# A change to a kernel

A Trainium2 kernel in raw Bass. Each change is traced through the code before it is run; then its result is given, and at the end why.

## The inputs

From the reference program:

~~~python
kernel_name = 'mk_decoder_preln_d2_seqx_r8_4beb38'
~~~

The reference program's inputs, by name, type and shape:

~~~text
x: float32 [4, 256, 256]
ctx_512: float32 [4, 1601, 64]
L0_attn_Wk: float32 [256, 256]
L0_attn_Wv: float32 [256, 256]
L0_attn_Wr: float32 [256, 256]
L0_attn_Wo: float32 [256, 256]
L0_attn_time_decay: float32 [16, 16]
L0_attn_time_first: float32 [16, 16]
L0_xattn_Wq: float32 [2048, 256]
L0_xattn_w_kc_q: float32 [16, 128, 192]
L0_xattn_w_kc_kv: float32 [16, 128, 64]
L0_xattn_W_qr: float32 [16, 192, 64]
L0_xattn_W_kr: float32 [16, 64, 64]
L0_xattn_Wo: float32 [256, 2048]
L0_ffn_gate_weight: float32 [8, 256]
L0_ffn_w1: float32 [8, 256, 256]
L0_ffn_w2: float32 [8, 256, 256]
L1_attn_w_qkv: float32 [3072, 256]
L1_attn_w_o: float32 [256, 2048]
L1_attn_qn_g: float32 [128]
L1_attn_qn_b: float32 [128]
L1_attn_kn_g: float32 [128]
L1_attn_kn_b: float32 [128]
L1_xattn_Wq: float32 [256, 256]
L1_xattn_Wkv_expand: float32 [512, 64]
L1_xattn_Wout: float32 [256, 256]
L1_ffn_router_w: float32 [16, 256]
L1_ffn_router_bias: float32 [16]
L1_ffn_Wu: float32 [16, 256, 128]
L1_ffn_Wg: float32 [16, 256, 128]
L1_ffn_Wd: float32 [16, 128, 256]
L1_ffn_Su: float32 [1, 256, 256]
L1_ffn_Sg: float32 [1, 256, 256]
L1_ffn_Sd: float32 [1, 256, 256]
~~~

## The kernel

This version passes the check below. Parts that the changes do not touch are left out, as marked.

~~~python
from contextlib import ExitStack
import numpy as np
import concourse.bass as bass
from concourse import mybir
P = 128
F32 = mybir.dt.float32
F32R = mybir.dt.float32r
BF16 = mybir.dt.bfloat16
ALU = mybir.AluOpType
ACT = mybir.ActivationFunctionType
AX = mybir.AxisListType.X
LN_EPS = 1e-5
B, T, C = 4, 256, 256
NT = B * T // P
KC = C // P
HALF = 512
L = 1601
LT = (L + P - 1) // P
LREST = L - (LT - 1) * P
D = 64
H = 16
PAIRS = H // 2
# ... lines 23 to 28 left out
class PsumBanks:
# ... lines 30 to 32 left out
        self.taken = {e: 0 for e in emptied}
# ... lines 34 to 47 left out
    def emptied(self, key):
        _, by, n = self.jobs[key]
# ... lines 50 to 54 left out
def decoder(nc, x, ctx_512, L0_attn_Wk, L0_attn_Wv, L0_attn_Wr, L0_attn_Wo, L0_attn_time_decay, L0_attn_time_first,
# ... lines 56 to 60 left out
    with ExitStack() as ctx:
        base = [nc.sbuf_base]
        def sb(name, shape, dt=F32):
            return ctx.enter_context(nc.sbuf_tensor(name, shape, dt))
        def sem(name):
            return ctx.enter_context(nc.semaphore(name))
        X = sb("X", [P, NT, C])
        ident = sb("ident", [P, P])
# ... lines 69 to 71 left out
        ones = sb("ones", [P, P])
        pool_tick = sb("pool_tick", [P, 8])
        arena = nc.sbuf_base
        room = nc.sbuf_usable_end - arena
        def at(name, offset, shape, dt=F32):
            size = int(np.prod(shape[1:])) * 4
            assert offset + size <= room, (name, offset + size, room)
            return nc.alloc_sbuf_tensor_at(name, shape, dt, offset=arena + offset)
# ... lines 80 to 83 left out
        PS = ctx.enter_context(nc.psum_tensor("PS", [P, 8 * 512], F32))
# ... lines 85 to 96 left out
        KVR = at("KVR", 91168, [P, B, LT, D])
# ... lines 98 to 100 left out
        DUP = at("DUP", 192768, [P, LT, 2 * D])
# ... lines 102 to 111 left out
        WkrT = at("WkrT", 24576, [D, H * D])
        x_woT = at("x_woT", 28672, [P, H, C])
        W1 = at("W1", 65536, [P, KC, H * QW])
        W2 = at("W2", 112672, [P, PAIRS, 2, 256])
        cosq = at("cosq", 129056, [P, 3, HALF])
        sinq = at("sinq", 135200, [P, 3, HALF])
        zc = at("zc", 141344, [P, 2, 3, HALF])
        zs = at("zs", 153632, [P, 2, 3, HALF])
        qlo = [at("qlo0", 165920, [P, HALF], F32R), at("qlo1", 199424, [P, HALF], F32R)]
# ... lines 121 to 135 stand in the diff
        f_w2 = at("f_w2", 16384, [P, E0, KC, C])
        f_rev = at("f_rev", 36352, [P, NT, E1])
        f_tri = at("f_tri", 37376, [P, P])
        f_l = at("f_l", 38400, [P, NT, E1])
# ... lines 140 to 223 left out
        q_moved = [sem("query_low_parts_moved_even"), sem("query_low_parts_moved_odd")]
# ... lines 225 to 245 left out
        phase_ended = sem("phase_ended")
# ... lines 247 to 260 left out
        wqr_shift = sem("wqr_shifted")
        q_high = sem("query_high_parts")
        dup_ready = sem("kv_duplicated")
# ... lines 264 to 280 stand in the diff
        comb_ready = sem("combine_ready")
        sq_ready = sem("squares_ready")
        m_part = sem("rotated_parts")
# ... lines 284 to 286 left out
        si_ready = sem("sums_inverted")
        sn_ready = sem("softmax_ready")
        mask_set = sem("causal_mask_ready")
# ... lines 290 to 307 stand in the diff
        def expert(w, e):
            return w[:, e, :] if len(w.shape) == 3 else w[:, e, :, :].rearrange("p k i -> p (k i)")
        A_UNITS = [(b, g, st) for b in range(B) for g in range(HKV) for st in range(2)]
# ... lines 311 to 313 left out
        def ended(eng, n):
            eng.drain().then_inc(phase_ended, 1)
            eng.wait_ge(phase_ended, 4 * (n + 1))
        @block.tensor
        def _(pe):
# ... lines 319 to 323 left out
            def mm(o, a, b, start=True, stop=True, **kw):
                return nc.tensor.matmul(o, a, b, start=start, stop=stop, **kw)
# ... lines 326 to 419 left out
            def q_job(n):
# ... lines 421 to 423 left out
                for c, r in enumerate((zc, zs)):
                    mm(ps[0:64, :], W2[:, p, c, 0:64], r[:, s, 0, :], c == 0, False, skip_group_check=True)
                    mm(ps[64:128, :], W2[:, p, c, 192:256], r[:, s, 2, :], c == 0, False, skip_group_check=True)
                for c, r in enumerate((zc, zs)):
                    last = mm(ps, W2[:, p, c, 64:192], r[:, s, 1, :], False, c == 1, skip_group_check=True)
                last.then_inc(filled, 1)
            wait_ht(1)
            z_jobs(0)
            for n in range(2 * PAIRS):
                if n + 1 < 2 * PAIRS:
# ... lines 434 to 512 stand in the diff
            turn_x(2)
            ended(pe, 4)
            pe.wait_ge(moe0_loaded, 16 * 5)
# ... lines 516 to 524 left out
            def rank0():
# ... lines 526 to 528 left out
                mm(ps[:, 0:NT * E0], ones[:, :], f_pre[:, :, 0:E0], False, True).then_inc(filled, 1)
            def up0(n, it):
                e, cols = n // 2, slice(n % 2 * HALF, (n % 2 + 1) * HALF)
# ... lines 532 to 696 left out
            def up1(key, by, i, n):
                e, cols = n // 2, slice(n % 2 * HALF, (n % 2 + 1) * HALF)
# ... lines 699 to 725 left out
        def _(act):
            steps = [0]
            def link(ins):
                steps[0] += 1
                ins.then_inc(act_step, 1)
                act.wait_ge(act_step, steps[0])
# ... lines 732 to 751 left out
            nc.scalar.activation(r_dec[:, :], r_dec[:, :], ACT.Exp, scale=-1.0).then_inc(decay_exp, 1)
            link(nc.scalar.activation(r_tf[:, :], r_tf[:, :], ACT.Exp))
            ht_out(0)
            for ct in range(KC):
                for half in range(2):
                    cols = slice(half * HALF, (half + 1) * HALF)
                    act.wait_ge(*banks.emptied(("kvr", 0, ct, half)))
                    nc.scalar.activation(r_w[:, ct, cols], r_w[:, ct, cols], ACT.Exp).then_inc(w_exp, 1)
            for ct in range(KC):
                for half in range(2):
                    cols = slice(half * HALF, (half + 1) * HALF)
                    ps = banks.take(("kvr", 2, ct, half), "act")
                    act.wait_ge(*banks.filled(("kvr", 2, ct, half)))
                    nc.scalar.activation(r_sig[:, ct, cols], ps, ACT.Sigmoid).then_inc(emptied["act"], 1)
# ... lines 766 to 770 left out
            for g in range(2):
                for kc in range(KC):
                    act.wait_ge(*banks.filled(("ht", 1, g, kc)))
                    nc.scalar.activation(z_HTh[:, g, kc, :], banks.bank(("ht", 1, g, kc)), ACT.Copy).then_inc(x_high1, 1)
# ... lines 775 to 778 left out
            nc.scalar.activation(*wqr_half(1), ACT.Copy).then_inc(wqr_shift, 1)
            for g in range(2):
                copy_out(("wkr", g), WkrT[:, g * HALF:(g + 1) * HALF], lambda ps: ps[0:D, :])
# ... lines 782 to 784 left out
            for n in range(2 * PAIRS):
                p, half = n // 2, n % 2
                act.wait_ge(*banks.filled(("q", p, half)))
                for s in range(2):
                    rows = slice(s * D, (s + 1) * D)
# ... lines 790 to 837 stand in the diff
            copy_out(("gT", 0), g_T[:, 0, :], lambda ps: ps[:, 0:E0])
            copy_out(("gT", 1), g_T[:, 1, :], lambda ps: ps[:, 0:E0])
            for half in range(2):
                for kc in range(KC):
                    cols = slice(half * HALF, (half + 1) * HALF)
                    nc.scalar.activation(f_HTh[:, kc, cols], HT[2][:, kc, cols], ACT.Copy).then_inc(x_high0, 1)
            def weights_high(e):
                if e >= 3:
                    act.wait_ge(*banks.filled(("d0", 2 * e - 5, 1)))
                for i, w in enumerate((f_w1, f_w2)):
                    nc.scalar.activation(f_wh[:, e % 3, i, :], expert(w, e), ACT.Copy).then_inc(w_high0, 1)
            def gelus(n):
# ... lines 850 to 857 left out
                nc.scalar.activation(f_hh[:, n % 3, :, :], f_h[:, n % 3, :, :], ACT.Copy).then_inc(h_high0, 1)
# ... lines 859 to 861 left out
            for n in range(2 * E0):
# ... lines 863 to 865 left out
                if n == 0:
                    act.wait_ge(e_shift, 1)
                    nc.scalar.activation(f_e[:, :, 0:E0], f_b[:, :, 0:E0], ACT.Exp).then_inc(e_exp, 1)
# ... lines 869 to 881 left out
            def scaled(n):
                act.wait_ge(hinv_ready, n + 1)
                act.wait_ge(m_sum, n + 1)
                for h in range(4):
                    m1 = a_m1[:, n % 6, h * P:(h + 1) * P]
                    ins = nc.scalar.activation(m1, m1, ACT.Copy, scale=a_ss[:, n % 4, h:h + 1])
# ... lines 888 to 905 left out
            def softmax_units(tag, units, base_n, scale):
                for k in range(len(units) + 3):
                    if k < len(units):
# ... lines 909 to 914 left out
                        for i in range(st + 1):
                            ps = banks.take((tag, "s", k, i), "act")
                            for j in range(per):
                                h = i * per + j
                                ins = nc.scalar.activation(s_sc[:, k % 4, h, 0:nk], ps[:, j * nk:(j + 1) * nk], ACT.Exp,
                                                           bias=s_nb[:, k % 3, h:h + 1], scale=scale,
                                                           accum_out=s_sm[:, k % 3, h:h + 1])
# ... lines 922 to 983 left out
        def _(dve):
            steps = [0]
            def link(ins):
                steps[0] += 1
                ins.then_inc(dve_step, 1)
                dve.wait_ge(dve_step, steps[0])
# ... lines 990 to 1016 left out
            def added(tag):
                def add(t):
# ... lines 1019 to 1038 left out
            for ct in range(KC):
                for half in range(2):
                    cols = slice(half * HALF, (half + 1) * HALF)
# ... lines 1042 to 1074 left out
            for p in range(PAIRS):
                ps = banks.take(("w2", p), "dve")
                dve.wait_ge(*banks.filled(("w2", p)))
                src = ps.rearrange("p (c w) -> p c w", c=2)
# ... lines 1079 to 1081 left out
                V.tensor_copy(W2[:, p, :, 192:256], src[:, :, 192:256]).then_inc(emptied["dve"], 1)
            ended(dve, 1)
            dve.wait_ge(rope_loaded, 32)
            def rotate(n):
                p, half, s = n // 2, n % 2, n % 2
                for j in range(3):
# ... lines 1088 to 1093 left out
                    V.tensor_tensor(zs[:, s, j, :], ps, sinq[:, j, :], ALU.mult).then_inc(emptied["dve"], 1)
            def lows(n):
# ... lines 1096 to 1098 left out
                if n >= 2:
                    dve.wait_ge(q_moved[s], 32 * (n // 2))
                for i in range(2):
                    rows = slice(i * D, (i + 1) * D)
                    hi = QALL[rows, p, 2 * half:2 * half + 2, i, :].bitcast(F32)
                    ins = V.tensor_tensor(qlo[s][rows, :].rearrange("p (b t) -> p b t", b=2),
                                          ps[rows, :].rearrange("p (b t) -> p b t", b=2), hi, ALU.subtract)
                ins.then_inc(emptied["dve"], 1)
            rotate(0)
            for n in range(2 * PAIRS):
                if n + 1 < 2 * PAIRS:
# ... lines 1110 to 1165 stand in the diff
            def bcast(a, n):
                return a.unsqueeze(2).to_broadcast([P, a.shape[1], n])
            def first_choice(src, E, dst, m):
                link(V.tensor_reduce(f_mx[:, m, :], src, AX, ALU.max))
                link(V.tensor_tensor(f_v[:, :, 0:E], src, bcast(f_mx[:, m, :], E), ALU.is_equal))
                link(V.tensor_tensor(f_v[:, :, 0:E], f_v[:, :, 0:E], f_rev[:, :, 0:E], ALU.mult))
                link(V.tensor_reduce(f_mx[:, 3, :], f_v[:, :, 0:E], AX, ALU.max))
                link(V.tensor_tensor(dst, f_v[:, :, 0:E], bcast(f_mx[:, 3, :], E), ALU.is_equal))
            for half in range(2):
                for kc in range(KC):
                    cols = slice(half * HALF, (half + 1) * HALF)
                    dve.wait_ge(x_high0, KC * half + kc + 1)
                    V.tensor_tensor(f_HTl[:, kc, cols], HT[2][:, kc, cols], f_HTh[:, kc, cols].bitcast(F32),
                                    ALU.subtract).then_inc(x_low0, 1)
            def weights_low(e):
                for i, (w, wl) in enumerate(((f_w1, f_w1l), (f_w2, f_w2l))):
                    dve.wait_ge(w_high0, 2 * e + i + 1)
                    V.tensor_tensor(expert(wl, e), expert(w, e), f_wh[:, e % 3, i, :].bitcast(F32),
                                    ALU.subtract).then_inc(w_low0, 1)
# ... lines 1185 to 1191 left out
            V.tensor_tensor(f_b[:, :, 0:E0], lg, bcast(f_mx[:, 0, :], E0), ALU.subtract).then_inc(e_shift, 1)
            link(V.memset(f_pre[:, 0, :], 0.0))
            for t in range(1, NT):
                dve.wait_ge(mask_ready, t - 1) if t > 1 else None
                V.tensor_tensor(f_pre[:, t, 0:E0], f_pre[:, t - 1, 0:E0], f_oh[:, t - 1, 0:E0], ALU.add).then_inc(mask_ready, 1)
# ... lines 1197 to 1205 left out
            def weigh(key, n, e):
# ... lines 1207 to 1210 left out
                for tt in range(2):
                    t = 4 * (n % 2) + 2 * key[2] + tt
                    ins = V.scalar_tensor_tensor(X[:, t, :], ps[:, tt * C:(tt + 1) * C], f_comb[:, t, e:e + 1], X[:, t, :],
# ... lines 1214 to 1246 left out
            def parts(n):
# ... lines 1248 to 1252 left out
                src, m1, m2 = ps.rearrange("p (h d) -> p h d", h=4), m1_of(n), a_m2[:, n % 2, :].rearrange("p (h d) -> p h d", h=4)
# ... lines 1254 to 1275 left out
            def softmax_units(tag, units, base_n, scale, after):
                for k in range(len(units) + 4):
                    if k < len(units):
                        st = units[k][-1]
                        per = 4 // (st + 1)
                        for i in range(st + 1):
                            key = (tag, "s", k, i)
                            dve.wait_ge(*banks.filled(key))
                            ins = V.tensor_reduce(s_mx[:, k % 3, i * per:(i + 1) * per],
# ... lines 1285 to 1310 left out
            for half in range(2):
                for kc in range(KC):
                    cols = slice(half * HALF, (half + 1) * HALF)
# ... lines 1314 to 1349 left out
        def _(pool):
            G = nc.gpsimd
            steps = [0]
            def link(ins):
                steps[0] += 1
                ins.then_inc(pool_step, 1)
                pool.wait_ge(pool_step, steps[0])
            link(G.memset(r_ones[:, :], 1.0))
            G.memset(ones[:, :], 1.0).then_inc(ones_set, 1)
            G.memset(KVR[:, :, LT - 1, :], 0.0).then_inc(kv_cleared, 1)
# ... lines 1360 to 1366 left out
            pool.drain().then_inc(kv_roped, 1)
            ended(pool, 0)
            G.memset(W2[:, :, :, :], 0.0).then_inc(w2_cleared, 1)
            def split(p):
                w = W1[:, :, 3 * P * p:3 * P * (p + 1)]
                link(G.tensor_copy(z_w[p][0][:, :, :], w))
                G.tensor_tensor(z_w[p][1][:, :, :], w, z_w[p][0][:, :, :].bitcast(F32), ALU.subtract).then_inc(w1_split, 1)
# ... lines 1374 to 1376 left out
            def doubled(b):
                for s in range(2):
                    G.tensor_copy(DUP[:, :, s * D:(s + 1) * D], KVR[:, b, :, :]).then_inc(dup_ready, 1)
            doubled(0)
            for p in range(2, PAIRS):
                if p == PAIRS - 1:
                    pool.wait_ge(*banks.filled(("z", 0, 1, 2)))
                split(p)
# ... lines 1385 to 1419 stand in the diff
                pool.wait_ge(gqa_bcast, 16 * 6)
                gain, bias = a_gb[:, 2 * i, :], a_gb[:, 2 * i + 1, :]
                link(G.tensor_tensor(a_gc[:, i, s, :], a_cos[:, s, :], gain, ALU.mult))
                link(G.tensor_tensor(a_gs[:, i, s, 0:64], a_sin[:, s, 0:64], gain[:, 64:128], ALU.mult))
                link(G.tensor_tensor(a_gs[:, i, s, 64:128], a_sin[:, s, 64:128], gain[:, 0:64], ALU.mult))
                link(G.tensor_tensor(a_bt[:, i, s, :], a_cos[:, s, :], bias, ALU.mult))
                link(G.tensor_tensor(a_tmp[:, s, 0:64], a_sin[:, s, 0:64], bias[:, 64:128], ALU.mult))
                link(G.tensor_tensor(a_tmp[:, s, 64:128], a_sin[:, s, 64:128], bias[:, 0:64], ALU.mult))
                link(G.tensor_tensor(a_bt[:, i, s, :], a_bt[:, i, s, :], a_tmp[:, s, :], ALU.add))
                pool.drain().then_inc(tables_ready, 1)
            for n in range(2 * E0):
# ... lines 1431 to 1433 left out
                G.tensor_tensor(f_hl[:, n % 3, :, :], f_h[:, n % 3, :, :], f_hh[:, n % 3, :, :].bitcast(F32),
                                ALU.subtract).then_inc(h_low0, 1)
            ended(pool, 5)
            def rotated(n):
                pool.wait_ge(m_part, n + 1)
                G.tensor_tensor(a_m1[:, n % 6, :], a_m1[:, n % 6, :], a_m2[:, n % 2, :], ALU.add).then_inc(m_sum, 1)
            def biased(n):
# ... lines 1441 to 1443 left out
                G.tensor_tensor(m1, m1, a_bt[:, i, s, :].unsqueeze(1).to_broadcast([P, 4, P]), ALU.add).then_inc(qk_ready, 1)
# ... lines 1445 to 1450 left out
            G.memset(y_v[:, :, :, :, :], 0.0).then_inc(v_cleared, 1)
            def over_sums(n, unit, base_n):
                nk = P * (unit[-1] + 1)
                pool.wait_ge(si_ready, base_n + n + 1)
                for h in range(4):
                    ins = G.tensor_scalar(s_sc[:, n % 4, h, 0:nk], s_sc[:, n % 4, h, 0:nk], s_ri[:, n % 4, h:h + 1], 1.0,
# ... lines 1457 to 1461 left out
            def masked_keys(k, heads=range(8)):
                ct, b = k // B, k % B
                for h in heads:
                    ins = G.tensor_scalar(y_km[:, b, ct, h, :], y_kr[:, ct, b * T:(b + 1) * T], y_hm[:, h:h + 1], 1.0,
# ... lines 1466 to 1485 left out
            for n in range(2 * E1X):
# ... lines 1487 to 1489 left out
                G.tensor_tensor(m_hl[:, n % 3, :], m_h[:, n % 3, :], m_hh[:, n % 3, :].bitcast(F32), ALU.subtract).then_inc(h_low, 1)
            ended(pool, 9)
        @block.sync
        def _(sp):
            xv = x.rearrange("b (t p) c -> (b t) p c", p=P)
            ov = out.rearrange("b (t p) c -> (b t) p c", p=P)
            sp.dma_start(ident[:, :], ident_c).then_inc(consts_loaded, 16)
# ... lines 1497 to 1505 left out
            for b in range(B):
                whole = (LT - 1) * P
                sp.dma_start(KVR[:, b, 0:LT - 1, :], ctx_512[b, 0:whole, :].rearrange("(t p) d -> p t d", p=P)).then_inc(kv_loaded, 16)
                sp.dma_start(KVR[0:LREST, b, LT - 1, :], ctx_512[b, whole:L, :]).then_inc(kv_loaded, 16)
# ... lines 1510 to 1519 left out
            for n in range(2 * PAIRS):
                p, half, s = n // 2, n % 2, n % 2
                sp.wait_ge(*banks.emptied(("q", p, half)))
                for i in range(2):
# ... lines 1524 to 1529 stand in the diff
            sp.dma_start(f_tri[:, :], tri_c).then_inc(moe0_loaded, 16)
            sp.dma_start(f_w1[:, :, :, :], L0_ffn_w1.rearrange("e (k p) i -> p e k i", p=P)).then_inc(moe0_loaded, 16)
            sp.dma_start(f_w2[:, :, :, :], L0_ffn_w2.rearrange("e (k p) i -> p e k i", p=P)).then_inc(moe0_loaded, 16)
            sp.dma_start(a_nat[:, :, :], L1_attn_w_qkv.rearrange("(o p) c -> p o c", p=P)).then_inc(gqa_loaded, 16)
            sp.dma_start(a_wo[:, :, :], L1_attn_w_o.rearrange("(o p) k -> p o k", p=P)).then_inc(gqa_loaded, 16)
            sp.wait_ge(phase_ended, 4 * 5)
            sp.dma_start(a_cos[:, :, :], cos1_c).then_inc(gqa_bcast, 16)
            sp.dma_start(a_sin[:, :, :], sin1_c).then_inc(gqa_bcast, 16)
            for i, a in enumerate((L1_attn_qn_g, L1_attn_qn_b, L1_attn_kn_g, L1_attn_kn_b)):
                sp.dma_start(a_gb[:, i, :], a.partition_broadcast(P)).then_inc(gqa_bcast, 16)
            sp.wait_ge(phase_ended, 4 * 6)
# ... lines 1541 to 1545 left out
            for b in range(B):
                sp.dma_start(y_lat[:, 2 * b:2 * b + 2, :], ctx_512[b, 0:T, :].rearrange("(t p) d -> p t d", p=P)).then_inc(lat_loaded, 16)
# ... lines 1548 to 1561 left out
            sp.wait_ge(phase_ended, 4 * 10)
# ... lines 1563 to 1565 left out
def shape_constants():
# ... lines 1567 to 1573 left out
    half = QW // 2
# ... lines 1575 to 1580 left out
    rows = lambda t: t.reshape(LT, P, D).transpose(1, 0, 2)
# ... lines 1582 to 1586 left out
    rows = lambda t: np.concatenate([t, t], -1).reshape(2, P, P).transpose(1, 0, 2)
# ... lines 1588 to 1600 left out
def kernel(**inputs):
# ... lines 1602 to 1608 left out
    for name in _INS + _CONSTS:
        a = _np.ascontiguousarray(inputs[name] if name in inputs else consts[name])
        arrays[f"in_{name}_dram"] = a
        args.append(nc.dram_tensor(f"in_{name}_dram", a.shape, _mybir.dt.from_np(a.dtype), kind="ExternalInput").ap())
    for i, (shape, dtype) in enumerate(_OUTS):
        dt = _mybir.dt.from_np(_np.dtype(dtype))
        args.append(nc.dram_tensor(f"out_{i}_dram", shape, dt, kind="ExternalOutput").ap())
# ... lines 1616 to 1619 left out
~~~

## The check

Each version is built for the chip and then run in the instruction-level simulator with its race detector on. The run must end, and the outputs must be finite and agree with the reference within bounds. A version can fail by a data race, a semaphore race, a deadlock, NaN or inf, wrong values, a read of memory that it has not written, or a refusal by the build. The simulator fills memory that was never written with NaN and refuses most reads of bytes that still belong to an earlier tile. The race detector takes semaphore waits and drains, with what follows from them, as order. Queue order serves between TensorE's matmuls and transposes, except in the row-tile case below; on another engine it does not order a compute instruction's write after an earlier compute instruction's read, whatever the distance. It also counts as data races, when nothing orders them, two engines on one PSUM bank and 32-partition quadrant, reads included; two matmuls from different row tiles of one tiling mode into one bank and quadrant; and two Pool instructions in which different Q7 cores both read or both write the same 16 partitions, the cores being counted from each operand's start partition. A wait on an engine's compute instruction covers its earlier compute instructions. Most reads of SBUF or PSUM bytes last written under another tensor's name are refused, padding included.

## Change 1, to the kernel above

~~~diff
--- before.py
+++ after.py
@@ -121,15 +121,16 @@
         QALL = at("QALL", 0, [P, PAIRS, B, 2, T], F32R)
         z_w = [[at(f"z_w{p}{i}", 8192 * (p or PAIRS - 1) + 3072 * i, [P, KC, 3 * P], F32R) for i in range(2)] for p in range(PAIRS)]
         z_HTh, z_HTl = at("z_HTh", 176384, [P, 2, KC, HALF], F32R), at("z_HTl", 168192, [P, 2, KC, HALF], F32R)
-        KH = [at("KH0", 65536, [P, L + 1], F32R), at("KH1", 80576, [P, L + 1], F32R)]
-        KL = [at("KL0", 71968, [P, L + 1], F32R), at("KL1", 104480, [P, L + 1], F32R)]
-        SC = [[at(f"S{s}{h}", 112672 + 6432 * (2 * s + h), [P, L]) for h in range(2)] for s in range(2)]
-        PT = at("PT", 138432, [P, 2, LT, P])
+        KH = [at("KH0", 65536, [P, L + 1], F32R), at("KH1", 78400, [P, L + 1], F32R)]
+        KL = [at("KL0", 71968, [P, L + 1], F32R), at("KL1", 145152, [P, L + 1], F32R)]
+        PW = [at(f"PW{c}", 104480 + 4096 * c, [P, 2 * HALF]) for c in range(6)] + [at("PW6", 133152, [P, HALF])]
+        ACC = at("ACC", 129056, [P, 2 * HALF])
+        LATE = at("LATE", 124960, [P, 4, HALF])
+        QM = [at(f"QM{i}", 135200 + 2048 * i, [P, HALF], F32R) for i in range(2)]
+        WS = [at(f"WS{i}", 139296 + 2048 * i, [P, HALF]) for i in range(2)]
+        pm = [at(f"pm{i}", 143392 + 128 * i, [P, 2, 2, 4]) for i in range(2)]
+        nm = [at(f"nm{i}", 143456 + 32 * i, [P, 4]) for i in range(2)]
         CTX = at("CTX", 151744, [P, PAIRS, B * T])
-        QC = [at(f"QC{s}", 78400 + 1024 * s, [P, 2, P], F32R) for s in range(2)]
-        mx = at("mx", 80448, [P, 2, 2, 2])
-        sm = at("sm", 80512, [P, 2, 2])
-        ri = at("ri", 80544, [P, 2, 2])
         g_nat = at("g_nat", 34816, [E0, C])
         g_T = at("g_T", 35840, [P, KC, E0])
         f_w1 = at("f_w1", 0, [P, E0, KC, C])
@@ -264,17 +265,21 @@
         kt_full = sem("keys_turned")
         kh_ready = sem("key_high_parts")
         kl_ready = sem("key_low_parts")
-        qc_ready = sem("query_tile_ready")
-        sc_full = sem("scores_filled")
-        sc_out = sem("scores_emptied")
-        p_exp = sem("probs_exponentiated")
-        p_rec = sem("prob_sums_inverted")
-        p_norm = sem("probs_normalised")
-        t_full = sem("turned_filled")
-        t_act = sem("turned_emptied_by_act")
-        t_dve = sem("turned_emptied_by_dve")
-        av_full = sem("context_filled")
-        av_out = sem("context_emptied")
+        rows_set = sem("key_pads_set")
+        qh_moved = sem("query_high_rows_moved")
+        nat_full = sem("plain_scores_filled")
+        nat_read = sem("plain_scores_reduced")
+        mx_ready = sem("query_maxima_ready")
+        mt_full = sem("query_maxima_turned")
+        qm_ready = sem("maximum_rows_ready")
+        st_full = sem("turned_scores_filled")
+        p_ready = sem("weights_exponentiated")
+        ctx_part = sem("context_chunks_added")
+        ctx_read = sem("context_moved_out")
+        acc_step = sem("weights_added_by_pool")
+        sum_ready = sem("weight_sums_by_key_ready")
+        sum_full = sem("weight_sums_filled")
+        norm_done = sem("context_normalised")
         mask_ready = sem("expert_choice_ready")
         e_shift = sem("logits_shifted")
         e_exp = sem("logits_exponentiated")
@@ -290,18 +295,28 @@
         tables_ready = sem("head_rotation_tables_ready")
         m_scaled = sem("rotated_scaled")
         hinv_ready = sem("head_deviations_inverted")
-        TURNED_BY_ACT, TURNED_BY_DVE = (0, 1, 2, 4, 5, 6), (3, 7)
-        def turn_bank(r):
-            return PS[:, (4 + r % 3) * 512:(5 + r % 3) * 512]
-        def turned_out(tile_n, r):
-            by, taken = (t_act, TURNED_BY_ACT) if r in TURNED_BY_ACT else (t_dve, TURNED_BY_DVE)
-            return by, len(taken) * tile_n + taken.index(r) + 1
-        def before(b, v, k):
-            if not isinstance(v, int) or v >= k:
-                return b, v - k
-            return (b - 1, v - k + 2 * PAIRS) if b > 0 else None
-        def turned_part(r):
-            return (P, 4 * (r % 4), 4) if r % 4 < 3 else (LREST, 12, 1)
+        UNITS = B * PAIRS
+        CHUNKS = 7
+        G_ALL = UNITS * CHUNKS
+        LEAD = 9
+        ADDS = 4
+        SLOTS = range(-LEAD, G_ALL + 13)
+        MISC = PS[:, 7 * 512:8 * 512]
+        CTX_BANK = PS[:, 6 * 512:7 * 512]
+        def due(g, after):
+            u, r = divmod(g - after, CHUNKS)
+            return u if r == 0 and 0 <= u < UNITS else None
+        def keys_due(g):
+            u, c = divmod(g, CHUNKS)
+            b, q = divmod(u - 2, PAIRS)
+            return (b + 1, q) if c == 1 and 0 <= q < 4 and 0 <= b < B - 1 else None
+        def key_bank(b, q):
+            n = 7 if b else (7, 4, 5, 6)[q]
+            return PS[:, n * 512:(n + 1) * 512]
+        def plain_bank(n):
+            return (4, 0, 2)[n % 3] if n < CHUNKS else 4
+        def context_at(g):
+            return [k for k in (g - 2, g - 1) if g % 2 and 0 <= k < G_ALL]
         def wqr_half(s):
             swapped, plain = (w[:, :].rearrange("r (h s i) -> r h s i", h=H, s=2) for w in (WqrS, WqrT))
             return swapped[:, :, s, :], plain[:, :, 1 - s, :]
@@ -434,79 +449,96 @@
                     z_jobs(n + 1)
                 q_job(n)
             ended(pe, 2)
-            def keys(b):
+            misc_users = []
+            def misc_taken(sem_read, value):
+                if misc_users:
+                    pe.wait_ge(*misc_users[-1])
+                misc_users.append((sem_read, value))
+            def keys(b, q):
                 pe.wait_ge(dup_ready, 2 * (b + 1))
-                for g in range(4):
-                    if b > 0 and g < 3:
-                        pe.wait_ge(*turned_out(16 * b - 3, (6, 7, 5)[g]))
-                    if g == 3:
-                        pe.wait_ge(kl_ready, 4 * b + 1)
-                    for i, lt in enumerate(range(4 * g, min(4 * g + 4, LT))):
-                        w = P if lt < LT - 1 else LREST
-                        last = nc.tensor.transpose(turn_bank(g)[:, i * P:i * P + w], DUP[0:w, lt, :], ident[0:w, 0:w])
-                    last.then_inc(kt_full, 1)
-            def scores(b, v, st, hd):
-                pe.wait_ge(qc_ready, 16 * b + v + 1)
-                n = 2 * (16 * b + v) + hd
-                for half, chunks in enumerate((((0, 512), (512, 1024)), ((1024, 1536), (1536, L + 1)))):
-                    if not isinstance(n, int) or n > 0:
-                        pe.wait_ge(sc_out, 2 * n - 1 + half)
-                    for a, z in chunks:
-                        mm(PS[:, a:z], QC[st][:, hd, :], KH[b % 2][:, a:z], True, False)
-                        last = mm(PS[:, a:z], QC[st][:, hd, :], KL[b % 2][:, a:z], False, True)
-                    last.then_inc(sc_full, 1)
-            def turns(b, v, st, hd):
-                pe.wait_ge(p_norm, 2 * (16 * b + v) + hd + 1)
-                for i in range(4):
-                    r = 4 * hd + i
-                    if r >= 3:
-                        pe.wait_ge(*turned_out(16 * b + v, r - 3))
-                    elif isinstance(v, int) and v == 14 and b + 1 < B:
-                        pe.wait_ge(kl_ready, 4 * (b + 1) + (4, 2, 3)[r])
-                    elif not isinstance(v, int) or 16 * b + v > 0:
-                        pe.wait_ge(*turned_out(16 * b + v - 1, (6, 7, 5)[r]))
-                    ps = turn_bank(r)
-                    for c, lt in enumerate(range(4 * i, min(4 * i + 4, LT))):
-                        w = P if lt < LT - 1 else LREST
-                        last = nc.tensor.transpose(ps[0:w, c * P:(c + 1) * P], SC[st][hd][:, lt * P:lt * P + w], ident[:, :])
-                    last.then_inc(t_full, 1)
-            def context(b, v, st):
-                pe.wait_ge(t_act, len(TURNED_BY_ACT) * (16 * b + v + 1))
-                pe.wait_ge(t_dve, len(TURNED_BY_DVE) * (16 * b + v + 1))
-                if not isinstance(v, int) or 16 * b + v > 0:
-                    pe.wait_ge(av_out, 16 * b + v)
-                for lt in range(LT):
+                misc_taken(kl_ready, 4 * b + q + 1) if b or q == 0 else None
+                ps = key_bank(b, q)
+                for i, lt in enumerate(range(4 * q, min(4 * q + 4, LT))):
                     w = P if lt < LT - 1 else LREST
-                    for hd in range(2):
-                        last = mm(PS[hd * D:(hd + 1) * D, 3584 + st * P:3584 + (st + 1) * P],
-                                  KVR[0:w, b, lt, :], PT[0:w, hd, lt, :], lt == 0, lt == LT - 1)
-                last.then_inc(av_full, 1)
-            def tile(b, v, st):
-                last, used = before(b, v, 1), before(b, v, 2)
-                scores(b, v, st, 0)
-                if used:
-                    context(*used, st)
-                if last:
-                    turns(*last, 1 - st, 0)
-                scores(b, v, st, 1)
-                if last:
-                    turns(*last, 1 - st, 1)
-            keys(0)
-            for b in range(B):
-                pe.wait_ge(kl_ready, 4 * (b + 1))
-                tile(b, 0, 0)
-                tile(b, 1, 1)
-                with pe.Fori(1, PAIRS - 1) as j:
-                    tile(b, 2 * j, 0)
-                    tile(b, 2 * j + 1, 1)
-                tile(b, 14, 0)
-                if b + 1 < B:
-                    keys(b + 1)
-                tile(b, 15, 1)
-            context(B - 1, 14, 0)
-            for hd in range(2):
-                turns(B - 1, 15, 1, hd)
-            context(B - 1, 15, 1)
+                    last = nc.tensor.transpose(ps[:, i * P:i * P + w], DUP[0:w, lt, :], ident[0:w, 0:w])
+                last.then_inc(kt_full, 1)
+            def plain_scores(n):
+                u, i = divmod(n, CHUNKS)
+                b, p = divmod(u, PAIRS)
+                if n == 0:
+                    pe.wait_ge(rows_set, 1)
+                    for s in range(2):
+                        pe.wait_ge(q_moved[s], 32 * PAIRS)
+                if n >= CHUNKS:
+                    pe.wait_ge(nat_read, n)
+                elif n >= 3:
+                    pe.wait_ge(nat_read, n - 2)
+                if i == 0 and p == 0:
+                    pe.wait_ge(kl_ready, 4 * (b + 1))
+                for h in range(2):
+                    ps = PS[:, (plain_bank(n) + h) * 512:(plain_bank(n) + h + 1) * 512]
+                    for st in range(2) if i == 6 else (i // 3,):
+                        a, z = (0, HALF) if i < 6 else (st * P, st * P + 66)
+                        k0 = 3 * HALF if i == 6 else i % 3 * HALF
+                        last = mm(ps[:, a:z], QALL[h * D:(h + 1) * D, p, b, h, st * P:(st + 1) * P],
+                                  KH[b % 2][h * D:(h + 1) * D, k0:k0 + z - a])
+                last.then_inc(nat_full, 1)
+            def turn_maxima(u):
+                pe.wait_ge(mx_ready, u + 1)
+                misc_taken(qm_ready, u + 1)
+                nc.tensor.transpose(MISC[0:4, 0:P], nm[u % 2][:, :], ident[:, :]).then_inc(mt_full, 1)
+            def turned_scores(g):
+                u, c = divmod(g, CHUNKS)
+                b, p = divmod(u, PAIRS)
+                if c == 0:
+                    pe.wait_ge(qh_moved, 32 * (u + 1))
+                    pe.wait_ge(qm_ready, u + 1)
+                if g >= 2:
+                    pe.wait_ge(p_ready, g - 1)
+                for j in range(2 if c < 6 else 1):
+                    lt = 2 * c + j
+                    w = P if c < 6 else LREST + 1
+                    n = 2 * (g % 2) + j
+                    ps = PS[0:w, n * 512:(n + 1) * 512]
+                    mm(ps, KH[b % 2][:, lt * P:lt * P + w], QALL[:, p, b, :, :], True, False)
+                    last = mm(ps, KL[b % 2][0:68, lt * P:lt * P + w], QM[u % 2][0:68, :], False, True)
+                last.then_inc(st_full, 1)
+            def context(g):
+                u, c = divmod(g, CHUNKS)
+                b = u // PAIRS
+                pe.wait_ge(p_ready, g + 1)
+                if c == 0 and u > 0:
+                    pe.wait_ge(ctx_read, u)
+                for j in range(2 if c < 6 else 1):
+                    lt = 2 * c + j
+                    w = P if c < 6 else LREST
+                    for h in range(2):
+                        last = mm(CTX_BANK[h * D:(h + 1) * D, 0:T], KVR[0:w, b, lt, :],
+                                  PW[c][0:w, j * HALF + h * T:j * HALF + (h + 1) * T], lt == 0, lt == LT - 1)
+                last.then_inc(ctx_part, 1)
+            def weight_sums(u):
+                pe.wait_ge(sum_ready, u + 1)
+                misc_taken(norm_done, u + 1)
+                for h in range(2):
+                    mm(MISC[h * D:(h + 1) * D, 0:T], ones[:, 0:D], WS[u % 2][:, h * T:(h + 1) * T], True, False)
+                for h in range(2):
+                    last = mm(MISC[h * D:(h + 1) * D, 0:T], ones[0:LREST, 0:D], PW[6][0:LREST, h * T:(h + 1) * T], False, True)
+                last.then_inc(sum_full, 1)
+            for q in range(4):
+                keys(0, q)
+            for g in SLOTS:
+                if due(g, -1) is not None:
+                    turn_maxima(due(g, -1))
+                if 0 <= g < G_ALL:
+                    turned_scores(g)
+                if 0 <= g + LEAD < G_ALL:
+                    plain_scores(g + LEAD)
+                for k in context_at(g):
+                    context(k)
+                if keys_due(g):
+                    keys(*keys_due(g))
+                if due(g, 11) is not None:
+                    weight_sums(due(g, 11))
             ended(pe, 3)
             for t in range(NT):
                 out_product(("xo", t), [(CTX[:, p, t * P:(t + 1) * P], U[:, p, :]) for p in range(PAIRS)])
@@ -790,48 +822,38 @@
                     src = banks.bank(("q", p, half))[rows, :].rearrange("p (b t) -> p b t", b=2)
                     nc.scalar.activation(QALL[rows, p, 2 * half:2 * half + 2, s, :], src, ACT.Copy).then_inc(q_high, 1)
             ended(act, 2)
-            def keys(b):
-                for g in range(4):
-                    act.wait_ge(kt_full, 4 * b + g + 1)
-                    w = min(HALF, L - g * HALF)
-                    nc.scalar.activation(KH[b % 2][:, g * HALF:g * HALF + w], turn_bank(g)[:, 0:w], ACT.Copy).then_inc(kh_ready, 1)
-            def exps(b, v, st, hd):
-                act.wait_ge(sc_out, 2 * (2 * (16 * b + v) + hd + 1))
-                nc.scalar.activation(SC[st][hd][:, :], SC[st][hd][:, :], ACT.Exp, bias=mx[:, st, hd, 1:2], scale=-1.0,
-                                     accum_out=sm[:, st, hd:hd + 1]).then_inc(p_exp, 1)
-            def turned(b, v, groups):
-                for r in groups:
-                    act.wait_ge(t_full, 8 * (16 * b + v) + r + 1)
-                    if r == 0 and (not isinstance(v, int) or 16 * b + v > 0):
-                        act.wait_ge(av_full, 16 * b + v)
-                    rows, lt, n = turned_part(r)
-                    nc.scalar.activation(PT[0:rows, r // 4, lt:lt + n, :], turn_bank(r)[0:rows, 0:n * P], ACT.Copy).then_inc(t_act, 1)
-            def context(b, j, v, st):
-                act.wait_ge(av_full, 16 * b + v + 1)
-                nc.scalar.activation(CTX[:, j, (2 * b + st) * P:(2 * b + st + 1) * P],
-                                     PS[:, 3584 + st * P:3584 + (st + 1) * P], ACT.Copy).then_inc(av_out, 1)
-            def tile(b, v, st, used_j):
-                last, used = before(b, v, 1), before(b, v, 2)
-                exps(b, v, st, 0)
-                if used:
-                    context(used[0], used_j, used[1], st)
-                if last:
-                    turned(*last, TURNED_BY_ACT)
-                exps(b, v, st, 1)
-            keys(0)
-            for b in range(B):
-                tile(b, 0, 0, PAIRS - 1)
-                tile(b, 1, 1, PAIRS - 1)
-                with act.Fori(1, PAIRS - 1) as j:
-                    tile(b, 2 * j, 0, bass.ds(j - 1, 1))
-                    tile(b, 2 * j + 1, 1, bass.ds(j - 1, 1))
-                tile(b, 14, 0, PAIRS - 2)
-                if b + 1 < B:
-                    keys(b + 1)
-                tile(b, 15, 1, PAIRS - 2)
-            context(B - 1, PAIRS - 1, 14, 0)
-            turned(B - 1, 15, TURNED_BY_ACT)
-            context(B - 1, PAIRS - 1, 15, 1)
+            def keys(b, q):
+                act.wait_ge(kt_full, 4 * b + q + 1)
+                w = min(HALF, L - q * HALF)
+                nc.scalar.activation(KH[b % 2][:, q * HALF:q * HALF + w], key_bank(b, q)[:, 0:w], ACT.Copy).then_inc(kh_ready, 1)
+            def weights(g):
+                u, c = divmod(g, CHUNKS)
+                act.wait_ge(st_full, g + 1)
+                if u > 0:
+                    act.wait_ge(ctx_part, g - CHUNKS + 1)
+                    if c <= ADDS:
+                        act.wait_ge(acc_step, ADDS * (u - 1) + max(c, 1))
+                    elif c == 5:
+                        act.wait_ge(sum_ready, u)
+                    else:
+                        act.wait_ge(sum_full, u)
+                n = 2 * (g % 2)
+                rows, w = (P, 2 * HALF) if c < 6 else (LREST, HALF)
+                nc.scalar.activation(PW[c][0:rows, :], PS[0:rows, n * 512:n * 512 + w], ACT.Exp).then_inc(p_ready, 1)
+            def context_out(u):
+                b, p = divmod(u, PAIRS)
+                act.wait_ge(ctx_part, CHUNKS * (u + 1))
+                nc.scalar.activation(CTX[:, p, b * T:(b + 1) * T], CTX_BANK[:, 0:T], ACT.Copy).then_inc(ctx_read, 1)
+            for q in range(4):
+                keys(0, q)
+            for g in SLOTS:
+                if 0 <= g < G_ALL:
+                    weights(g)
+                for k in context_at(g):
+                    if k % CHUNKS == CHUNKS - 1:
+                        context_out(k // CHUNKS)
+                if keys_due(g):
+                    keys(*keys_due(g))
             ended(act, 3)
             turned_norm(2)
             ended(act, 4)
@@ -1110,56 +1132,62 @@
                     rotate(n + 1)
                 lows(n)
             ended(dve, 2)
-            def keys(b):
-                for g in range(4):
-                    dve.wait_ge(kh_ready, 4 * b + g + 1)
-                    w = min(HALF, L - g * HALF)
-                    cols = slice(g * HALF, g * HALF + w)
-                    V.tensor_tensor(KL[b % 2][:, cols], turn_bank(g)[:, 0:w], KH[b % 2][:, cols].bitcast(F32), ALU.subtract).then_inc(kl_ready, 1)
-            def scores_out(b, v, st, hd):
-                n = 2 * (16 * b + v) + hd
-                for half, (a, z) in enumerate(((0, 1024), (1024, L))):
-                    dve.wait_ge(sc_full, 2 * n + half + 1)
-                    if half == 0 and (not isinstance(v, int) or 16 * b + v >= 2):
-                        dve.wait_ge(t_full, 8 * (16 * b + v - 2) + 4 * hd + 4)
-                    if half == 1:
-                        dve.wait_ge(sc_out, 2 * n + 1)
-                    V.tensor_scalar(SC[st][hd][:, a:z], PS[:, a:z], -1.0, mx[:, st, hd, 0:1] if half else None,
-                                    ALU.mult, ALU.min, accum_out=mx[:, st, hd, half:half + 1]).then_inc(sc_out, 1)
-            def invert(b, v, st, hd):
-                dve.wait_ge(p_exp, 2 * (16 * b + v) + hd + 1)
-                V.reciprocal(ri[:, st, hd:hd + 1], sm[:, st, hd:hd + 1]).then_inc(p_rec, 1)
-            def turned(b, v, groups):
-                for r in groups:
-                    dve.wait_ge(t_full, 8 * (16 * b + v) + r + 1)
-                    if r == TURNED_BY_DVE[0] and (not isinstance(v, int) or 16 * b + v > 0):
-                        dve.wait_ge(av_full, 16 * b + v)
-                    rows, lt, n = turned_part(r)
-                    V.tensor_copy(PT[0:rows, r // 4, lt:lt + n, :], turn_bank(r)[0:rows, 0:n * P]).then_inc(t_dve, 1)
-            def tile(b, v, st):
-                last = before(b, v, 1)
-                scores_out(b, v, st, 0)
-                if last:
-                    invert(*last, 1 - st, 1)
-                invert(b, v, st, 0)
-                if last:
-                    turned(*last, TURNED_BY_DVE[:1])
-                scores_out(b, v, st, 1)
-                if last:
-                    turned(*last, TURNED_BY_DVE[1:])
-            keys(0)
-            for b in range(B):
-                tile(b, 0, 0)
-                tile(b, 1, 1)
-                with dve.Fori(1, PAIRS - 1) as j:
-                    tile(b, 2 * j, 0)
-                    tile(b, 2 * j + 1, 1)
-                tile(b, 14, 0)
-                if b + 1 < B:
-                    keys(b + 1)
-                tile(b, 15, 1)
-            invert(B - 1, 15, 1, 1)
-            turned(B - 1, 15, TURNED_BY_DVE)
+            def keys(b, q):
+                dve.wait_ge(kh_ready, 4 * b + q + 1)
+                w = min(HALF, L - q * HALF)
+                cols = slice(q * HALF, q * HALF + w)
+                V.tensor_tensor(KL[b % 2][0:D, cols], key_bank(b, q)[0:D, 0:w], KH[b % 2][0:D, cols].bitcast(F32),
+                                ALU.subtract).then_inc(kl_ready, 1)
+            def maxima(n):
+                u, i = divmod(n, CHUNKS)
+                dve.wait_ge(nat_full, n + 1)
+                if i == 0 and u >= 2:
+                    dve.wait_ge(mx_ready, u - 1)
+                k = plain_bank(n)
+                src = PS[:, k * 512:(k + 2) * 512].rearrange("p (h c) -> p h c", h=2)
+                if i < 6:
+                    ins = V.tensor_reduce(pm[u % 2][:, :, i // 3, i % 3], src, AX, ALU.max)
+                else:
+                    src = src[:, :, 0:2 * P].rearrange("p h (s c) -> p h s c", s=2)[:, :, :, 0:LREST]
+                    ins = V.tensor_reduce(pm[u % 2][:, :, :, 3], src, AX, ALU.max)
+                ins.then_inc(nat_read, 1)
+                if i == 6:
+                    dve.wait_ge(nat_read, n + 1)
+                    V.tensor_reduce(nm[u % 2][:, :].rearrange("p (h s) -> p h s", h=2), pm[u % 2][:, :, :, :], AX, ALU.max,
+                                    negate=True).then_inc(mx_ready, 1)
+            def maximum_rows(u):
+                dve.wait_ge(mt_full, u + 1)
+                if u >= 2:
+                    dve.wait_ge(st_full, CHUNKS * (u - 1))
+                V.tensor_tensor(QM[u % 2][64:68, :].rearrange("p (j t) -> p j t", j=4),
+                                MISC[0:4, 0:P].unsqueeze(1).to_broadcast([4, 4, P]),
+                                ident[0:4, 0:4].unsqueeze(2).to_broadcast([4, 4, P]), ALU.mult).then_inc(qm_ready, 1)
+            def key_sums(u):
+                dve.wait_ge(acc_step, ADDS * (u + 1))
+                dve.wait_ge(p_ready, CHUNKS * u + 6)
+                if u >= 2:
+                    dve.wait_ge(sum_full, u - 1)
+                V.tensor_reduce(WS[u % 2][:, :], LATE[:, :, :].rearrange("p k c -> p c k"), AX, ALU.add).then_inc(sum_ready, 1)
+            def normalised(u):
+                b, p = divmod(u, PAIRS)
+                dve.wait_ge(sum_full, u + 1)
+                link(V.reciprocal(MISC[:, 0:T], MISC[:, 0:T]))
+                dve.wait_ge(ctx_read, u + 1)
+                out_ = CTX[:, p, b * T:(b + 1) * T]
+                V.tensor_tensor(out_, out_, MISC[:, 0:T], ALU.mult).then_inc(norm_done, 1)
+            for q in range(4):
+                keys(0, q)
+            for g in SLOTS:
+                if due(g, -1) is not None:
+                    maximum_rows(due(g, -1))
+                if due(g, 12) is not None:
+                    normalised(due(g, 12))
+                if 0 <= g + LEAD < G_ALL:
+                    maxima(g + LEAD)
+                if keys_due(g):
+                    keys(*keys_due(g))
+                if due(g, 9) is not None:
+                    key_sums(due(g, 9))
             ended(dve, 3)
             turned_norm(2, added("xo"))
             ended(dve, 4)
@@ -1385,35 +1413,23 @@
             ended(pool, 2)
             for k in (*KH, *KL):
                 link(G.memset(k[:, L:L + 1].bitcast(F32), 0.0))
-            def query(b, j, v, st):
-                if not isinstance(v, int) or 16 * b + v >= 2:
-                    pool.wait_ge(sc_full, 4 * (16 * b + v - 1))
-                G.tensor_copy(QC[st][:, :, :], QALL[:, j, b, :, st * P:(st + 1) * P]).then_inc(qc_ready, 1)
-            def norm(b, v, st, hd):
-                pool.wait_ge(p_rec, 2 * (16 * b + v) + hd + 1)
-                G.tensor_tensor(pool_tick[:, 2 * st + hd:2 * st + hd + 1], ones[:, 0:1], ones[:, 0:1], ALU.mult)
-                G.tensor_scalar(SC[st][hd][:, :], SC[st][hd][:, :], ri[:, st, hd:hd + 1], 1.0,
-                                ALU.mult, ALU.mult).then_inc(p_norm, 1)
-            def tile(b, j, v, st):
-                norm(b, v, st, 0)
-                if not isinstance(v, int):
-                    query(b, j, v + 2, st)
-                elif b + 1 < B:
-                    query(b + 1, 0, v - 14, st)
-                norm(b, v, st, 1)
-            pool.wait_ge(q_moved[0], 32 * PAIRS)
-            pool.wait_ge(q_moved[1], 32 * PAIRS)
-            query(0, 0, 0, 0)
-            query(0, 0, 1, 1)
-            for b in range(B):
-                if b + 1 < B:
+            for k in KL:
+                link(G.memset(k[64:68, :].bitcast(F32), 1.0))
+            pool.drain().then_inc(rows_set, 1)
+            def added_up(u):
+                for i in range(ADDS):
+                    pool.wait_ge(p_ready, CHUNKS * u + i + 2)
+                    if i == 0 and u > 0:
+                        pool.wait_ge(sum_ready, u)
+                    if i > 0:
+                        pool.wait_ge(acc_step, ADDS * u + i)
+                    G.tensor_tensor(ACC[:, :], PW[0][:, :] if i == 0 else ACC[:, :], PW[i + 1][:, :], ALU.add).then_inc(acc_step, 1)
+            for u in range(UNITS):
+                b, p = divmod(u, PAIRS)
+                if p == 1 and b + 1 < B:
                     pool.wait_ge(kt_full, 4 * (b + 1))
                     doubled(b + 1)
-                with pool.Fori(0, PAIRS - 1) as j:
-                    tile(b, bass.ds(j + 1, 1), 2 * j, 0)
-                    tile(b, bass.ds(j + 1, 1), 2 * j + 1, 1)
-                tile(b, None, 14, 0)
-                tile(b, None, 15, 1)
+                added_up(u)
             ended(pool, 3)
             ended(pool, 4)
             def head_tables(i, s):
@@ -1524,6 +1540,16 @@
                     o = slice((1 - i) * D, (2 - i) * D)
                     sp.dma_start(QALL[o, p, 2 * half:2 * half + 2, i, :].bitcast(F32),
                                  qlo[s][i * D:(i + 1) * D, :].bitcast(F32).rearrange("p (b t) -> p b t", b=2)).then_inc(q_moved[s], 16)
+            for s in range(2):
+                sp.wait_ge(q_moved[s], 32 * PAIRS)
+            sp.wait_ge(phase_ended, 4 * 3)
+            for u in range(UNITS):
+                b, p = divmod(u, PAIRS)
+                if u >= 2:
+                    sp.wait_ge(st_full, CHUNKS * (u - 1))
+                for h in range(2):
+                    sp.dma_start(QM[u % 2][0:D, h * T:(h + 1) * T].bitcast(F32),
+                                 QALL[h * D:(h + 1) * D, p, b, h, :].bitcast(F32)).then_inc(qh_moved, 16)
             sp.wait_ge(phase_ended, 4 * 4)
             sp.dma_start(g_nat[:, :], L0_ffn_gate_weight).then_inc(moe0_loaded, 16)
             sp.dma_start(f_rev[:, :, :], rev_c).then_inc(moe0_loaded, 16)
~~~

### Trace

1. The hunks, in order.
 - Layout: KH1 and KL1 move; SC, PT, QC, mx, sm and ri are replaced by PW0..6, ACC, LATE, QM, WS, pm and nm.
 - Semaphores: the score and turn set is replaced by `rows_set`, `qh_moved`, `nat_full` through `norm_done`.
 - Helpers: UNITS 32, CHUNKS 7, LEAD 9, SLOTS -9..236; MISC is bank 7, CTX_BANK is bank 6.
 - PE: plain scores for maxima, turned scores in banks 0-3, context, weight sums.
 - ACT: key high parts, exponentials, context out. DVE: key low parts, maxima, maximum rows, key sums, normalising.
 - Pool: pads and ones rows in KL, then sums into ACC. SP: query rows DMAed into QM, counted on `qh_moved`.

2. Addresses. KH0 is 65536..71944, KL0 71968..78376, KH1 78400..84808, KVR 91168..104480. PW0..PW5 are 104480..129056, ACC 129056..133152, PW6 133152..135200, QM 135200..139296, WS 139296..143392. pm0 is 143392..143456, nm0 143456..143472, nm1 143488..143504, pm1 143520..143584. KL1 is 145152..151560 and CTX starts at 151744. These are disjoint. LATE is 124960..133152, which is exactly PW5 plus ACC; it returns in step 9.

3. First keys. `key_bank(0, q)` gives banks 7, 4, 5, 6. `plain_scores(0)` writes banks 4 and 5. Could it collide with a key reader? At i = 0, p = 0 it waits `kl_ready` 4, and each DVE subtraction follows ACT's copy through `kh_ready`. For n = 1..6 the banks are 0, 2, 4, 0, 2, 4. n = 3 waits `nat_read` 1 and n = 6 waits 4. From n = 7 on only banks 4/5 are used, with `nat_read` n. PE runs n = 8 at g = -1 and so has seen eight reads before `turned_scores(0)` writes banks 0/1.

4. Row tiles. The K = 64 plain matmuls of h = 0 and h = 1 start at rows 0 and 64 but write banks k and k + 1. For i = 6 both `st` writes share one row tile. K = 68 and K = 65 need the full rows. Context and weight sums put h in disjoint partition halves, so a `first_mm` clears only its own quadrants. One bank never receives two row tiles at once.

5. Pads and rows. LREST is 1601 - 1536 = 65; the last width is 66 and includes pad column 1601. Pool clears it in all four tensors, then sets KL rows 64:68 to 1, then `pool.drain().then_inc(rows_set, 1)`; PE waits `rows_set`. DVE writes KL rows 0:64 below column L. The maximum rows take one PSUM input and one SBUF input, both from partition 0, into QM rows 64:68. Every row read by `KL[0:68]` and `QM[0:68]` has a writer under its own name.

6. Bank 7 chain. `turn_maxima(0)` at g = -1 waits `kl_ready` 1; `turn_maxima(1)` at 6 waits `qm_ready` 1; `weight_sums(0)` at 11 waits `qm_ready` 2; `turn_maxima(2)` at 13 waits `norm_done` 1. DVE's normalising of unit 0 is at 12, before its maximum rows at 13. Keys of batch 1 begin at g = 15 after `qm_ready` 3. Could this cycle? PE reaches each DVE source in the same slot or an earlier one, and ACT's `context_out(0)` falls at g = 7. `context(14)` at g = 15 waits `ctx_read` 2, which ACT supplies in that slot after `weights(15)`, whose scores PE has already issued. No cycle appears. At g = 236 `normalised(31)` falls at 229, inside the range.

7. Weight buffers. ACT's `weights(7)` waits `ctx_part` 1 and `acc_step` 1; chunk 2 of unit 1 waits `acc_step` 2, matching the Pool add that reads PW2. Chunk 5 waits `sum_ready` 1 and chunk 6 waits `sum_full` 1. Pool's first add for unit 1 waits `sum_ready` 1. These close the write-after-read cases, PW5 and ACC under LATE included.

8. QM arrival. The SP code is `for u in range(UNITS):` with `if u >= 2: sp.wait_ge(st_full, CHUNKS * (u - 1))`, then two DMAs, each `.then_inc(qh_moved, 16)`. Units 0 and 1 have no wait between them, so four DMAs worth 64 are in flight on one semaphore. PE's first use is `pe.wait_ge(qh_moved, 32 * (u + 1))`, that is 32. Can 32 be reached without both of unit 0's DMAs? The Trainium skill's DMA page says completion is not FIFO per issuing engine, and that when DMAs in flight share a semaphore, early completions of a later one can fill the count. So 32 may consist of unit 1's increments.
 Does another wait close it? At c = 0 the only other waits are `qm_ready` 1, which concerns rows 64:68, and earlier counters that do not follow these DMAs. For u = 2, SP waits `st_full` 7, which PE reaches in unit 0 and which does not show unit 1's DMAs complete; PE's wait for 64 can again be met by unit 2's. In contrast, the older `q_moved` is split into even and odd, with `dve.wait_ge(q_moved[s], 32 * (n // 2))` ahead of buffer reuse. Nothing printed does the like here. The wait at g = 0 is ambiguous, and `QM[0][0:64]` may be read before it lands.

9. LATE. `key_sums(0)` at g = 9 reads `LATE[:, :, :]`. ACT wrote the first 4096 bytes as `PW[5]`, Pool the last 4096 as `ACC`; no printed line writes LATE. The waits order the data, and the sum PW5 + ACC is arithmetically right. Still, this read, of bytes last written under other names, is refused by the stated check. This is a second fault, reached nine slots after the first.

10. Remaining places. `nm` and `pm` reuse: u = 2 waits `mx_ready` 1 for pm, and nm's rewrite follows DVE's own `maximum_rows(u-2)` wait on `mt_full`. WS reuse waits `sum_full` u - 1. DUP for batch b + 1 waits `kt_full` 4(b + 1), and PE waits `dup_ready` 2(b + 2). KH0 is rewritten for batch 2 from g = 71, after batch 0's last turned scores at g = 55. These hold.

11. Weighing. Two faults stand: the shared `qh_moved` count (step 8) and the cross-name read of LATE (step 9). Both are there on every schedule. PE meets the `qh_moved` wait at g = 0, while DVE reads LATE at g = 9, so the semaphore race should be reported first. If same-queue DMA increments were taken as ordered, the refused read would be what stops the run. The forecast is a semaphore race on `qh_moved`.

Verdict before the run: it fails with a semaphore race (chance of passing: 12 in 100).

### Result

The version failed with a semaphore race.

~~~text
SemaphoreRace: PE (I-1106) waits for semaphore $161 query_high_rows_moved >= 32, which can be met by SP (I-16427) (incremented it to 16), SP (I-16428) (incremented it to 32) and also by SP (I-16429) (incremented it to 48), SP (I-16430) (incremented it to 64): on hardware the wait may pass after either.
~~~

## Trying a fix

Step 8: PE's wait for `query_high_rows_moved` >= 32 wants SP I-16427 and I-16428, but unit 1's I-16429 and I-16430 share the count. Each QM buffer needs its own semaphore. Step 9's `LATE` read also needs `PW[5]` and `ACC` to be views of it.

~~~diff
--- before.py
+++ after.py
@@ -124,7 +124,8 @@
         KH = [at("KH0", 65536, [P, L + 1], F32R), at("KH1", 78400, [P, L + 1], F32R)]
         KL = [at("KL0", 71968, [P, L + 1], F32R), at("KL1", 145152, [P, L + 1], F32R)]
-        PW = [at(f"PW{c}", 104480 + 4096 * c, [P, 2 * HALF]) for c in range(6)] + [at("PW6", 133152, [P, HALF])]
-        ACC = at("ACC", 129056, [P, 2 * HALF])
         LATE = at("LATE", 124960, [P, 4, HALF])
+        late_halves = [LATE[:, 2 * i:2 * i + 2, :].rearrange("p k c -> p (k c)") for i in range(2)]
+        PW = [at(f"PW{c}", 104480 + 4096 * c, [P, 2 * HALF]) for c in range(5)] + [late_halves[0], at("PW6", 133152, [P, HALF])]
+        ACC = late_halves[1]
         QM = [at(f"QM{i}", 135200 + 2048 * i, [P, HALF], F32R) for i in range(2)]
         WS = [at(f"WS{i}", 139296 + 2048 * i, [P, HALF]) for i in range(2)]
@@ -267,5 +268,5 @@
         kl_ready = sem("key_low_parts")
         rows_set = sem("key_pads_set")
-        qh_moved = sem("query_high_rows_moved")
+        qh_moved = [sem("query_high_rows_moved_even"), sem("query_high_rows_moved_odd")]
         nat_full = sem("plain_scores_filled")
         nat_read = sem("plain_scores_reduced")
@@ -492,5 +493,5 @@
                 b, p = divmod(u, PAIRS)
                 if c == 0:
-                    pe.wait_ge(qh_moved, 32 * (u + 1))
+                    pe.wait_ge(qh_moved[u % 2], 32 * (u // 2 + 1))
                     pe.wait_ge(qm_ready, u + 1)
                 if g >= 2:
@@ -1550,5 +1551,5 @@
                 for h in range(2):
                     sp.dma_start(QM[u % 2][0:D, h * T:(h + 1) * T].bitcast(F32),
-                                 QALL[h * D:(h + 1) * D, p, b, h, :].bitcast(F32)).then_inc(qh_moved, 16)
+                                 QALL[h * D:(h + 1) * D, p, b, h, :].bitcast(F32)).then_inc(qh_moved[u % 2], 16)
             sp.wait_ge(phase_ended, 4 * 4)
             sp.dma_start(g_nat[:, :], L0_ffn_gate_weight).then_inc(moe0_loaded, 16)
~~~

Unit u + 2 is issued only after `st_full` 7(u + 1), which follows PE's wait for unit u, so each parity's count contains exactly the two DMAs due. `LATE` keeps its addresses and now owns the bytes that ACT and Pool write. One more semaphore is used. The views must accept further slicing, as `ps.rearrange` results do. A later fault in this large rewrite, hidden by the first stop, is the main risk. Chance of passing: 77 in 100.

The patched version passed the check.

The pass confirms that a count per `QM` buffer removes the race, so the patch cures it. SP may still have the DMAs of both buffers in flight, and nothing of the change is given up. The `LATE` views passed along with it, but no run tested that hunk alone, so step 9's refusal is not proven. The patched version was not run on a chip.

## Why change 1 failed

The deciding rule is the one that the message states and that the Trainium skill's page "DMA: Bandwidth & Descriptors" gives: completion is not in order per issuing engine, and DMAs in flight on one semaphore can fill each other's count. Before the change Pool copied the queries into `QC`, counted on `qc_ready`, so that copy involved no DMA. On a chip the matmuls that read `QM[0][0:68, :]` could run before its rows 0:64 land; that page reports such stale reads on trn2.

The trace in hindsight. The forecast was right, and step 8 decided it. The second fault, step 9's read of `LATE` over bytes written as `PW[5]` and `ACC`, is gone from the patched version, where both are views of `LATE`. The failing run stopped earlier, so that refusal was never seen; it rests on the stated check. The patched version keeps the schedule, and its pass supports steps 3 to 7 and 10 in the simulator.

To carry over. When a change issues DMAs for two buffers ahead on one semaphore, check for each wait whether a later DMA, already issuable, can supply its count. Whether the semaphore is shared or kept per buffer, a later DMA on it is safe when it is ordered after the consumer's wait, or after the increments which that wait counts.
